# A change to a kernel

A Trainium2 kernel in raw Bass. Each change is traced through the code before it is run; then its result is given, and at the end why.

## The inputs

The reference program's inputs, by name, type and shape:

~~~text
x: float32 [8, 64, 128, 128]
L0_conv_ds_w3: float32 [4, 64, 64, 3, 3]
L0_conv_ds_b3: float32 [4, 64]
L0_conv_ds_w1: float32 [4, 64, 64]
L0_conv_ds_b1: float32 [4, 64]
L0_conv_kg_w1: float32 [8, 16]
L0_conv_kg_b1: float32 [8]
L0_conv_kg_w2: float32 [144, 8]
L0_conv_kg_b2: float32 [144]
L0_conv_lk_filter: float32 [16, 16, 13, 13]
L0_conv_fus_w: float32 [64, 64]
L0_conv_fus_b: float32 [64]
L0_conv_fin_w: float32 [64, 64]
L0_conv_fin_b: float32 [64]
L1_conv_w3: float32 [64, 64, 3, 3]
L1_conv_b3: float32 [64]
L1_conv_w5: float32 [64, 64, 5, 5]
L1_conv_b5: float32 [64]
L1_conv_wr: float32 [64, 10, 1, 1]
L1_conv_br: float32 [64]
~~~

## The kernel

This version passes the check below. Parts that the changes do not touch are left out, as marked.

~~~python
from contextlib import ExitStack
import numpy as np
import concourse.bass as bass
from concourse import mybir
F32 = mybir.dt.float32
F32R = mybir.dt.float32r
ALU = mybir.AluOpType
ACT = mybir.ActivationFunctionType
AX = mybir.AxisListType
P = 128
B, C, H, W = 8, 64, 128, 128
ATT = 16
NI = C - ATT
LK = 13
LEVELS = 4
EPS = 1e-5
NPAIR = H // 2
NPB, NCB = 7, 4
DYN = [(pb, cb) for pb in (2, 3, 4) for cb in (1, 2)]
ND = len(DYN)
NSTAT = NPB * NCB - ND
SIDE = {1: 64, 2: 32, 3: 16}
DIL = {1: 5, 2: 7, 3: 9}
def slot(dr, dc):
    return (dc // 2) * 4 + dr * 2 + dc % 2
def par(r):
    return slice((1 - r) * C, (2 - r) * C)
PIX = [(dr, dc) for dr in range(2) for dc in range(4)]
# ... lines 29 to 31 left out
    def start(self, image):
        self.base, self.n = self.per * image, 0
    def done(self, ins):
        ins.then_inc(self.sem, 1)
        self.n += 1
        assert self.n <= self.per
    def wait(self, eng):
        eng.wait_ge(self.sem, self.base + self.n)
    def at(self, eng, image, n):
        eng.wait_ge(self.sem, self.per * image + n)
def conv_kernel(nc, x, w3t, w1t, w1, b3, b1, kgw1t, kgb1, kgw2, kgb2, lkt, fus, fusb, fint, finb,
# ... lines 43 to 47 left out
    fs = nc.dram_tensor("features", (B, P, 4, NPAIR, 9), F32)
    cs = nc.dram_tensor("conv5_weights", (2, P, 15 * P), F32)
    with ExitStack() as ctx:
# ... lines 51 to 64 left out
        ps_main, ps_q = ps_all[:, 0:2, :], ps_all[:, 2:4, :]
# ... lines 66 to 73 left out
        lk_h = mb("lk_h", [P, NPB, NCB, P], F32R)
        lk_l = mb("lk_l", [P, NPB, NCB, P], F32R)
# ... lines 76 to 80 left out
        b1a = mb("b1a", [P, LEVELS])
        b3p = mb("b3p", [P, LEVELS])
# ... lines 83 to 99 left out
        kerr = mb("kerr", [P, 4, 9])
        stat = mb("stat", [P, 16, 6])
        rsum = mb("rsum", [P, 4])
# ... lines 103 to 110 left out
        def alone(eng):
            eng.sem_inc(passed, 1)
# ... lines 113 to 298 left out
        def product(pe, o, wh, wl, xh, xl, first, last):
            pe.matmul(o, wh, xh, start=first, stop=False, skip_group_check=True)
            pe.matmul(o, wh, xl, start=False, stop=False, skip_group_check=True)
            return pe.matmul(o, wl, xh, start=False, stop=last, skip_group_check=True)
        def large_filter(pe, o, fh, fl, p0, np_, nq, between):
            tiles = [(pb, cb) for pb in range(NPB) for cb in range(NCB) if (pb, cb) not in DYN] + DYN
            for k, (pb, cb) in enumerate(tiles):
# ... lines 306 to 308 left out
                mm = product(pe, o, lk_h[:, pb, cb, :], lk_l[:, pb, cb, :], fh[v], fl[v],
                             k == 0, k == len(tiles) - 1)
            return mm
        def lk_mid(t):
            return t[:, 2:5, 1:3, :].rearrange("p b c m -> p b (c m)")
        def dynamic_tiles(dve, steps, ker, hi, lo):
# ... lines 315 to 317 left out
            steps.done(dve.tensor_reduce(dcoef[:, :], dtap[:, :, :], AX.X, ALU.add))
# ... lines 319 to 330 left out
        DSTEPS = 6
# ... lines 332 to 345 left out
        GSTEPS = 6
        def group_mean_pe(pe, steps, image, s_avg):
            steps.at(pe, image, 1)
            pe.matmul(ps_gs[:, 0:1], gav[:, :], small[:, 0:1], start=True, stop=True,
                      skip_group_check=True).then_inc(s_avg, 1)
        def group_var_pe(pe, steps, image, s_avg):
            steps.at(pe, image, 4)
            pe.matmul(ps_gs[:, 1:2], gav[:, :], small[:, 3:4], start=True, stop=True,
                      skip_group_check=True).then_inc(s_avg, 1)
        def group_stats_act(act, steps, image, s_root):
            steps.at(act, image, 5)
            act.activation(small[:, 5:6], small[:, 4:5], ACT.Sqrt).then_inc(s_root, 1)
        def chain_pooled(pe, image, parts, s_sum, s_chain):
            if s_sum is not None:
                s_sum.at(pe, image, s_sum.per)
            k = 0
            for lv, n in parts:
                mm = pe.matmul(ps_chain[0:ATT, k:k + n], w1a[:, lv, :], rsum[:, k:k + n], start=(k == 0),
                               stop=True, skip_group_check=True)
                k += n
            mm.then_inc(s_chain, 1)
        def chain_hidden(pe, image, n, nparts, s_pooled, s_chain):
            pe.wait_ge(s_pooled, nparts * (image + 1))
            alone(pe)
            pe.matmul(ps_chain[0:ATT // 2, 8:8 + n], kg1[:, :], pooled[:, 0:n], start=True, stop=True,
                      skip_group_check=True).then_inc(s_chain, 1)
        def chain_taps(pe, image, n, s_hdn, s_chain):
            pe.wait_ge(s_hdn, image + 1)
            for t in range(9):
                mm = pe.matmul(ps_chain[:, 16 + n * t:16 + n * t + n], kg2[:, t, :], hdn[:, 0:n],
                               start=(t == 0), stop=True, skip_group_check=True)
            mm.then_inc(s_chain, 1)
        def chain_pooled_dve(dve, image, parts, s_pooled, s_chain):
            dve.wait_ge(s_chain, 3 * image + 1)
            k = 0
            for lv, n in parts:
                side = SIDE.get(lv, H)
                dve.tensor_scalar(pooled[:, k:k + n], ps_chain[0:ATT, k:k + n], 1.0 / (side * side),
                                  b1a[0:ATT, lv:lv + 1], ALU.mult, ALU.add).then_inc(s_pooled, 1)
                k += n
        def chain_taps_dve(dve, image, n, s_chain, s_ker):
            dve.wait_ge(s_chain, 3 * image + 3)
            dve.tensor_tensor(kerr[:, 0:n, :], ps_chain[:, 16:16 + 9 * n].rearrange("p (t k) -> p k t", k=n),
                              kb2[:, :].unsqueeze(1).to_broadcast([P, n, 9]), ALU.add).then_inc(s_ker, 1)
        def chain_act(act, image, n, s_chain, s_hdn):
            act.wait_ge(s_chain, 3 * image + 2)
            act.activation(hdn[:, 0:n], ps_chain[0:ATT // 2, 8:8 + n], ACT.Gelu, bias=kb1[:, 0:1]).then_inc(s_hdn, 1)
# ... lines 393 to 395 left out
        plen = {lv: SIDE[lv] + DIL[lv] + (SIDE[lv] + DIL[lv]) % 2 for lv in SIDE}
        p2 = sb("p2", [P, B, half[2], SIDE[2]], stack=st1)
        w3h = sb("w3h", [P, 3, 9, P], F32R, stack=st1)
        w3l = sb("w3l", [P, 3, 9, P], F32R, stack=st1)
        fa_h = sb("fa_h", [P, 3, 240], F32R, stack=st1)
        fa_l = sb("fa_l", [P, 3, 240], F32R, stack=st1)
        ga_h = sb("ga_h", [P, 8 * P + C], F32R, stack=st1)
        ga_l = sb("ga_l", [P, 8 * P + C], F32R, stack=st1)
# ... lines 404 to 412 left out
        with ExitStack() as st:
            def s1(name):
                return sem("p1_" + name, st)
            D1, S1, N1 = DIL[1], SIDE[1], half[1]
            NB1, NQ1 = N1 // 2, S1 // 4
            LEN1 = prow[1] * plen[1] + 2 * D1
            xc = sb("xc", [P, 2, 8, W], stack=st)
            pl1 = sb("pl1", [P, prow[1], S1], stack=st)
            nh = sb("nh1", [P, LEN1], F32R, stack=st)
            nl = sb("nl1", [P, LEN1], F32R, stack=st)
            rf = sb("rf1", [P, 2, 512], stack=st)
            rh = sb("rh1", [P, N1, S1 + 8], F32R, stack=st)
            rl = sb("rl1", [P, N1, S1 + 8], F32R, stack=st)
            fh = sb("fh1", [P, N1 + 6, NQ1 + 4], F32R, stack=st)
            fl = sb("fl1", [P, N1 + 6, NQ1 + 4], F32R, stack=st)
            z1 = sb("z1", [P, N1, S1], stack=st)
            lh = sb("lh1", [P, 512], F32R, stack=st)
            ll = sb("ll1", [P, 512], F32R, stack=st)
            rs = sb("rs1", [P, 4], stack=st)
            coef = sb("coef1", [P, 2], stack=st)
            zeros = sb("zeros1", [P, D1 * S1], stack=st)
            gst = sb("gst", [P, C], stack=st)
            stage = z1[:, :, :].rearrange("p a b -> p (a b)")[:, 0:9 * P].rearrange("p (t m) -> p t m", m=P)
            a_z = s1("a_z")
            a_ld = s1("a_ld")
            a_s = s1("a_s")
            a_p = s1("a_p")
            a_b = s1("a_b")
            a_g = s1("a_g")
# ... lines 442 to 448 stand in the diff
            bn_done = s1("bn_done")
            pl_done = s1("pl_done")
            p_acc = s1("p_acc")
            p2_done = s1("p2_done")
            halo = s1("halo")
            stats = Steps(s1("stats"), GSTEPS + 4)
            avg, root = s1("avg"), s1("root")
            n_f = s1("n_f")
            n_h = s1("n_h")
            n_l = s1("n_l")
            main = s1("main")
            mfree = s1("mfree")
            qful, qfree = s1("qful"), s1("qfree")
            r_h = s1("r_h")
            r_l = s1("r_l")
            f_h = s1("f_h")
            f_z = s1("f_z")
            sums = Steps(s1("sums"), 1)
            pooled_s, chain, hdn_s, ker_s = s1("pooled"), s1("chain"), s1("hdn"), s1("ker")
            dyn = Steps(s1("dyn"), DSTEPS)
            lk_f = s1("lk_f")
            l_h = s1("l_h")
            l_l = s1("l_l")
            zst = s1("zst")
            c_st = s1("c_st")
# ... lines 474 to 481 stand in the diff
                    sp.sem_inc(bn_done, 4)
                    sp.sem_inc(pl_done, 2)
                    sp.sem_inc(mfree, 2)
                    sp.sem_inc(qfree, 2)
                    sp.sem_inc(r_l, 2)
                    sp.sem_inc(l_l, 1)
                    sp.sem_inc(zst, 16)
                    def prep(i):
                        with sp.Fori(0, NX // 2) as t:
                            for h in range(2):
                                sp.wait_ge(bn_done, 2 * (NX * i + 2 * t + h + 1))
                                sp.wait_ge(pl_done, NX * i + 2 * t + h + 1)
# ... lines 494 to 497 left out
                        sp.wait_ge(pl_done, 2 + NX * (i + 1))
                        alone(sp)
                        sp.dma_start(pl1[0:C, D1 + N1:N1 + 2 * D1, :], pl1[C:P, D1:2 * D1, :]).then_inc(halo, 16)
                        sp.dma_start(pl1[C:P, 0:D1, :], pl1[0:C, N1:D1 + N1, :]).then_inc(halo, 16)
                    def store(i):
                        sp.wait_ge(qfree, 2 + Q * (i + 1))
                        alone(sp)
                        for r in range(2):
                            sp.dma_start(zs.ap()[i, :, N1 * r:N1 * r + N1, :],
                                         z1[r * C:r * C + C, :, :]).then_inc(zst, 16)
# ... lines 508 to 516 stand in the diff
                @block.gpsimd
                def _(pool):
                    def prep_chunk(i, c):
                        pool.wait_ge(xc_full[c % 2], 32 * (NX // 2 * i + c // 2 + 1))
                        v = xc[:, c % 2, :, :].rearrange("p (r a) (c b) -> p r a c b", a=2, b=2)
                        quad_sum(pool, pl1[:, D1 + 4 * c:D1 + 4 * c + 4, :], lambda a, b: v[:, :, a, :, b], p_acc,
                                 i * (2 * NX + 2) + 2 * c).then_inc(pl_done, 1)
                    def prep_rest(i):
                        pool.wait_ge(pl_done, 2 + NX * (i + 1))
                        v = pl1[:, D1:D1 + N1, :].rearrange("p (r a) (c b) -> p r a c b", a=2, b=2)
                        quad_sum(pool, p2[:, bass.ds(i, 1), :, :].rearrange("p i r c -> p (i r) c"),
                                 lambda a, b: v[:, :, a, :, b], p_acc, i * (2 * NX + 2) + 2 * NX).then_inc(p2_done, 1)
                    def norm(i):
                        for k, (r0, r1) in enumerate(pieces):
# ... lines 531 to 547 stand in the diff
                            pool.memset(t[0:C, 3:3 + N1, 1:2].bitcast(F32), 0.0).then_inc(f_z, 1)
# ... lines 549 to 559 stand in the diff
                        pool.memset(t[:, :, :].bitcast(F32), 0.0).then_inc(a_p, 1)
                    pool.memset(zeros[:, :], 0.0).then_inc(a_p, 1)
                    pool.wait_ge(a_p, 7)
                    for c in range(NX):
# ... lines 564 to 598 stand in the diff
                        else:
                            act.wait_ge(a_s, 2 * k)
                        for r in range(2):
                            hp = slice(r * C, r * C + C)
                            act.dma_start(stage[hp, :, hp], w3t[k + 1]).then_inc(a_ld, 16)
                    act.wait_ge(a_p, 7)
# ... lines 605 to 613 stand in the diff
                        dve.wait_ge(xc_full[c % 2], 32 * (NX // 2 * i + c // 2 + 1))
                        for e in range(2):
                            dve.bn_stats(stat[:, 2 * c + e, :],
                                         xc[:, c % 2, 4 * e:4 * e + 4, :].rearrange("p a b -> p (a b)")).then_inc(bn_done, 1)
                    def prep_rest(i):
                        dve.wait_ge(bn_done, 4 + 2 * NX * (i + 1))
                        alone(dve)
                        stats.start(i)
                        mean, rstd = gn0[:, bass.ds(i, 1), 0], gn0[:, bass.ds(i, 1), 1]
                        group_stats_dve(dve, stats, lambda v: dve.wait_ge(avg, v), lambda v: dve.wait_ge(root, v),
                                        i, stat[:, :, :].rearrange("p a b -> p (a b)"), mean, rstd)
                        k2 = float((H // S1) ** 2)
                        stats.done(dve.tensor_scalar(coef[:, 0:1], mean, k2, None, ALU.mult))
                        stats.done(dve.tensor_scalar(coef[:, 1:2], rstd, 1.0 / k2, None, ALU.mult))
                        stats.wait(dve)
                        for hf, r0 in ((0, 0), (1, D1 + N1)):
                            hp = slice(hf * C, hf * C + C)
                            stats.done(dve.tensor_scalar(pl1[hp, r0:r0 + D1, :].rearrange("p a b -> p (a b)"),
                                                         zeros[hp, :], coef[hp, 0:1], None, ALU.add))
                        stats.wait(dve)
                        dve.wait_ge(halo, 32 * (i + 1))
                        dve.wait_ge(p2_done, i + 1)
                    def norm(i, k):
                        r0, r1 = pieces[k]
# ... lines 638 to 693 stand in the diff
                    dve.memset(ga_h[:, :].bitcast(F32), 0.0).then_inc(a_b, 1)
                    dve.memset(ga_l[:, :].bitcast(F32), 0.0).then_inc(a_b, 1)
                    dve.wait_ge(a_b, 4)
                    n = 0
                    for k in range(3):
# ... lines 699 to 703 left out
                    for m in range(8):
                        o = slice(m * P + C, m * P + P)
                        dve.tensor_scalar(gst[:, :], gar[:, :], slm[:, m:m + 1], None, ALU.mult).then_inc(a_g, 1)
                        dve.wait_ge(a_g, n + 1)
                        dve.tensor_copy(ga_h[:, o], gst[:, :]).then_inc(a_g, 1)
                        dve.wait_ge(a_g, n + 2)
                        dve.tensor_tensor(ga_l[:, o], gst[:, :], ga_h[:, o].bitcast(F32),
# ... lines 711 to 714 left out
                    for k in range(3):
                        dve.wait_ge(a_ld, 32 * (k + 1))
                        dve.tensor_copy(w3h[:, k, :, :], stage).then_inc(a_s, 1)
                        dve.wait_ge(a_s, 2 * k + 1)
                        dve.tensor_tensor(w3l[:, k, :, :], stage, w3h[:, k, :, :].bitcast(F32),
                                          ALU.subtract).then_inc(a_s, 1)
                        for c in range(2 * k, 2 * k + 2 if k < 2 else NX):
                            prep_chunk(0, c)
                    dve.wait_ge(a_p, 7)
                    dve.wait_ge(a_s, 6)
# ... lines 725 to 796 stand in the diff
            def s1(name):
                return sem("pb_" + name, st)
            order = (3, 2)
            NB = {lv: half[lv] // 2 for lv in order}
            NQ = {lv: SIDE[lv] // 4 for lv in order}
            NBQ = {lv: 2 * NB[lv] * NQ[lv] for lv in order}
            LEN = {lv: prow[lv] * plen[lv] + 2 * DIL[lv] for lv in order}
            pl = {lv: sb(f"pl{lv}", [P, G, prow[lv], SIDE[lv]], stack=st) for lv in order}
            nh = {lv: sb(f"nh{lv}", [P, G, LEN[lv]], F32R, stack=st) for lv in order}
            nl = {lv: sb(f"nl{lv}", [P, G, LEN[lv]], F32R, stack=st) for lv in order}
            rh = {lv: sb(f"rh{lv}", [P, G, half[lv], SIDE[lv] + 8], F32R, stack=st) for lv in order}
            rl = {lv: sb(f"rl{lv}", [P, G, half[lv], SIDE[lv] + 8], F32R, stack=st) for lv in order}
            TOP = {2: 0, 3: half[2] + 3}
# ... lines 810 to 812 left out
            fh = {lv: fjh[:, :, TOP[lv]:TOP[lv] + half[lv] + 6, 0:NQ[lv] + 4] for lv in order}
            fl = {lv: fjl[:, :, TOP[lv]:TOP[lv] + half[lv] + 6, 0:NQ[lv] + 4] for lv in order}
            z = {lv: sb(f"z{lv}", [P, G, half[lv], SIDE[lv]], stack=st) for lv in order}
            lh = {lv: sb(f"lh{lv}", [P, G, NBQ[lv]], F32R, stack=st) for lv in order}
            ll = {lv: sb(f"ll{lv}", [P, G, NBQ[lv]], F32R, stack=st) for lv in order}
            dt_h = sb("dt_h", [P, G, ND, P], F32R, stack=st)
            dt_l = sb("dt_l", [P, G, ND, P], F32R, stack=st)
            rf = sb("rfb", [P, 2, 512], stack=st)
# ... lines 821 to 825 left out
            convs = [(3, None, ps_stat[:, 0:G * half[3] * SIDE[3]])] + [(2, j, ps_main[:, j, :]) for j in range(G)]
            relus = [(0, slice(j * 128, j * 128 + 128)) for j in range(G)] + [(1 - j, slice(0, 512)) for j in range(G)]
            rf_used = (0, 0, 0, G)
            QF, QY = NI1, NI1 + 4
            Q = QY + 16
            ps_j = ps_edge[:, 0:G * NJ * NQ[2]].rearrange("p (g n q) -> p g n q", g=G, q=NQ[2])
            ps_lk = {lv: ps_j[:, :, TOP[lv]:TOP[lv] + half[lv], 0:NQ[lv]] for lv in order}
# ... lines 833 to 841 left out
            n_h, n_l = s1("n_h"), s1("n_l")
            main = s1("main")
            mfree = s1("mfree")
            r_h = s1("r_h")
            r_l = s1("r_l")
            qful, qfree = s1("qful"), s1("qfree")
            f_h, f_z = s1("f_h"), s1("f_z")
            pooled_s, chain, hdn_s, ker_s = s1("pooled"), s1("chain"), s1("hdn"), s1("ker")
            dyn = Steps(s1("dyn"), NI1 * DSTEPS)
            z_up = s1("z_up")
            dt_f = s1("dt_f")
            lk_f = s1("lk_f")
            l_h = s1("l_h")
            l_l = s1("l_l")
            zst = s1("zst")
            def nview(a, lv):
                d, n, m = DIL[lv], prow[lv], plen[lv]
                return a[lv][:, :, d:d + n * m].rearrange("p g (r c) -> p g r c", c=m)[:, :, :, 0:SIDE[lv]]
            def tiles_of(k):
                if k == NI1 - 1:
                    return lk_mid(lk_h), lk_mid(lk_l)
                return (t[:, k % G, :, :].rearrange("p (b c) m -> p b (c m)", b=3) for t in (dt_h, dt_l))
            with nc.Block() as block:
                @block.sync
                def _(sp):
                    sp.sem_inc(mfree, 2 * G)
                    sp.sem_inc(r_l, 2 * G)
                    sp.sem_inc(qfree, 2)
                    sp.sem_inc(l_l, 2)
                    sp.sem_inc(zst, 16)
                    sp.sem_inc(z_up, 1)
                    def halos(g):
                        for k, lv in enumerate(order):
# ... lines 875 to 883 left out
                    def store(g):
                        sp.wait_ge(qfree, 2 + Q * (g + 1))
                        alone(sp)
                        for j in range(G):
                            for r in range(2):
                                sp.dma_start(zs2.ap()[G * g + j, :, half[2] * r:half[2] * r + half[2], :],
                                             z[2][r * C:r * C + C, j, :, :]).then_inc(zst, 16)
                    sp.wait_ge(zero, 2)
                    halos(0)
                    with sp.Fori(0, NG - 1) as g:
                        halos(g + 1)
                        store(g)
                    store(NG - 1)
                    sp.wait_ge(zst, 16 + 32 * G * NG)
                @block.gpsimd
                def _(pool):
# ... lines 900 to 903 left out
                    def norm(g):
                        for k, lv in enumerate(order):
                            pool.wait_ge(n_h, 2 * g + k + 1)
                            for j in range(G):
                                pool.tensor_tensor(nview(nl, lv)[:, j], pl[lv][:, j, :, :],
                                                   nview(nh, lv)[:, j].bitcast(F32), ALU.subtract).then_inc(n_l, 1)
                    def body(g, last):
                        for k, (lv, j) in enumerate(items):
                            pool.wait_ge(r_h, NI1 * g + k + 1)
                            s, (b, c) = SIDE[lv], relus[k]
                            pool.tensor_tensor(rl[lv][:, j, :, 2:2 + s],
                                               rf[:, b, c].rearrange("p (r c) -> p r c", c=s),
                                               rh[lv][:, j, :, 2:2 + s].bitcast(F32), ALU.subtract).then_inc(r_l, 1)
                        if not last:
                            pool.wait_ge(n_l, NI1 * (g + 1))
                            alone(pool)
                            sums3(g + 1)
                        pool.wait_ge(qfree, 2 + Q * g + QY)
                        alone(pool)
                        for lv in order:
                            n, q = half[lv], NQ[lv]
                            for t in (fh[lv], fl[lv]):
                                for j in range(G):
                                    pool.memset(t[0:C, j, 3:3 + n, 1:2].bitcast(F32), 0.0).then_inc(f_z, 1)
                                    pool.memset(t[C:P, j, 3:3 + n, 1 + q:2 + q].bitcast(F32), 0.0).then_inc(f_z, 1)
# ... lines 929 to 945 left out
                    def norm(g):
                        for k, lv in enumerate(order):
                            act.wait_ge(halo[lv], 32 * G * (g + 1))
                            for j in range(G):
                                ins = act.activation(nview(nh, lv)[:, j], pl[lv][:, j, :, :], ACT.Identity)
                            ins.then_inc(n_h, 1)
# ... lines 952 to 1149 left out
        kerr = mb("kerr_all", [P, B, 9])
        rsum = mb("rsum_all", [P, B])
        pooled = mb("pooled_all", [ATT, B])
        hdn = mb("hdn_all", [ATT // 2, B])
        NT = NPAIR // 8
# ... lines 1155 to 1266 left out
                    def store(i, t):
                        sp.wait_ge(x_o, 2 + 2 * (NT * i + t + 1))
                        alone(sp)
                        sp.dma_start(xs.ap()[i, :, 8 * t:8 * t + 8, :], xr[:, t % NS, :, :]).then_inc(x_st[t % NS], 16)
# ... lines 1271 to 1406 left out
                    def r_low(i, t):
                        n = NT * i + t
                        dve.wait_ge(r_f, n + 1)
                        dve.wait_ge(r_h, n + 1)
                        dve.tensor_tensor(rl[:, t % 2, :, 2:2 + W], rf[:, :, :], rh[:, t % 2, :, 2:2 + W].bitcast(F32),
                                          ALU.subtract).then_inc(r_l, 1)
# ... lines 1413 to 1591 left out
            dyn, d_h, d_l = Steps(sl("dyn"), 11), sl("d_h"), sl("d_l")
# ... lines 1593 to 1595 left out
            stats = Steps(sl("stats"), GSTEPS + 2)
# ... lines 1597 to 1624 left out
                    def features(n):
                        sp.wait_ge(r_d, 6 * n + 2)
                        alone(sp)
                        sp.wait_ge(v_l, 9 * n + 1)
                        alone(sp)
                        sp.wait_ge(e_d, 2 * n + 2)
                        alone(sp)
                        load_f(n + 1)
# ... lines 1633 to 1977 left out
                    def attention(a, c):
                        pe.wait_ge(l_l, 4 * a + c + 1)
                        for dc in range(4):
                            pe.wait_ge(qfree, 16 * a + 4 * c + dc + 1)
                            product(pe, ps_all[:, 3 + dc, :], ga_h[:, dc, :], ga_l[:, dc, :], lh[:, c % 2, :],
                                    ll[:, c % 2, :], True, True).then_inc(qful, 1)
# ... lines 1984 to 2018 left out
        GR = 4
        NV = NPAIR // (4 * GR)
        NG1 = B * NV
        NK = 6
# ... lines 2023 to 2087 left out
            vh = sb("vh", [P, 2, NK, GR, W + 4], F32R, stack=st)
            vl = sb("vl", [P, 2, NK, GR, W + 4], F32R, stack=st)
# ... lines 2090 to 2126 left out
                    def store(i, v):
                        sp.wait_ge(o_done, 4 + NV * i + v + 1)
                        alone(sp)
                        for r in range(2):
                            sp.dma_start(op[i, :, 4 * GR * v:4 * GR * (v + 1), r, :],
                                         ot[par(r), v % 2, :, :]).then_inc(stored[v % 2], 16)
# ... lines 2133 to 2355 left out
    for dr, dc in PIX:
# ... lines 2357 to 2400 left out
~~~

## The check

Each version is built for the chip and then run in the instruction-level simulator with its race detector on. The run must end, and the outputs must be finite and agree with the reference within bounds. A version can fail by a data race, a semaphore race, a deadlock, NaN or inf, wrong values, a read of memory that it has not written, or a refusal by the build. The simulator fills memory that was never written with NaN and refuses most reads of bytes that still belong to an earlier tile.

## Change 1, to the kernel above

~~~diff
--- before.py
+++ after.py
@@ -442,7 +442,7 @@
             NA_G = 3 + 3 * 8
             NX = 8
             NCH = S1 // 16
-            QF, QL, QY = 3, 5, 6
+            QL, QY = 2, 6
             Q = QY + 8
             pieces = [(0, 8 + 2 * D1)] + [(8 * k + 2 * D1, 8 * k + 8 + 2 * D1) for k in range(1, NCH)]
             xc_full = [s1("xc_full0"), s1("xc_full1")]
@@ -474,8 +474,12 @@
             ps_lk = ps_edge
             def nview(a, r0, r1):
                 return a[:, D1:D1 + prow[1] * plen[1]].rearrange("p (r c) -> p r c", c=plen[1])[:, r0:r1, 0:S1]
-            def prep_at(k, last):
-                return [] if last else [(0, 1), (2, 3), (4,), ()][k]
+            def images(eng, body):
+                body(0, None, 1)
+                with eng.Fori(0, B - 2) as j:
+                    body(j + 1, j, j + 2)
+                body(B - 1, B - 2, None)
+                body(None, B - 1, None)
             with nc.Block() as block:
                 @block.sync
                 def _(sp):
@@ -508,9 +512,11 @@
                     for k, t in enumerate((c5_h, c5_l)):
                         sp.dma_start(cs.ap()[k], t[:, :, :, :].rearrange("p a b c -> p (a b c)").bitcast(F32)).then_inc(c_st, 16)
                     prep(0)
-                    with sp.Fori(0, B - 1) as i:
-                        prep(i + 1)
+                    prep(1)
+                    with sp.Fori(0, B - 2) as i:
+                        prep(i + 2)
                         store(i)
+                    store(B - 2)
                     store(B - 1)
                     sp.wait_ge(c_st, 32)
                     sp.wait_ge(zst, 16 + 32 * B)
@@ -531,17 +537,16 @@
                             pool.wait_ge(n_h, NCH * i + k + 1)
                             pool.tensor_tensor(nview(nl, r0, r1), pl1[:, r0:r1, :], nview(nh, r0, r1).bitcast(F32),
                                                ALU.subtract).then_inc(n_l, 1)
-                    def body(i, last):
-                        pool.wait_ge(n_l, NCH * (i + 1))
-                        alone(pool)
-                        for k in range(NCH):
-                            pool.wait_ge(r_h, NCH * i + k + 1)
-                            r = slice(8 * k, 8 * k + 8)
-                            pool.tensor_tensor(rl[:, r, 2:2 + S1],
-                                               rf[:, k % 2, :].rearrange("p (r c) -> p r c", c=S1),
-                                               rh[:, r, 2:2 + S1].bitcast(F32), ALU.subtract).then_inc(r_l, 1)
-                            for c in prep_at(k, last):
-                                prep_chunk(i + 1, c)
+                    def r_low(i, k):
+                        pool.wait_ge(r_h, NCH * i + k + 1)
+                        r = slice(8 * k, 8 * k + 8)
+                        pool.tensor_tensor(rl[:, r, 2:2 + S1], rf[:, k % 2, :].rearrange("p (r c) -> p r c", c=S1),
+                                           rh[:, r, 2:2 + S1].bitcast(F32), ALU.subtract).then_inc(r_l, 1)
+                    def outside(i, nxt):
+                        if nxt is None:
+                            pool.wait_ge(r_l, 2 + NCH * (i + 1))
+                        else:
+                            pool.wait_ge(n_l, NCH * (nxt + 1))
                         pool.wait_ge(qfree, 2 + Q * i + QL)
                         alone(pool)
                         for t in (fh, fl):
@@ -549,11 +554,25 @@
                             pool.memset(t[C:P, 3:3 + N1, 1 + NQ1:2 + NQ1].bitcast(F32), 0.0).then_inc(f_z, 1)
                         pool.wait_ge(f_z, 4 * (i + 1))
                         alone(pool)
-                        if not last:
-                            for c in range(NX - 3, NX):
-                                prep_chunk(i + 1, c)
-                            prep_rest(i + 1)
-                            norm(i + 1)
+                    def body(i, prev, nxt):
+                        if i is None:
+                            return
+                        pool.wait_ge(n_l, NCH * (i + 1))
+                        alone(pool)
+                        r_low(i, 0)
+                        if nxt is not None:
+                            prep_chunk(nxt, 0)
+                            prep_chunk(nxt, 1)
+                        r_low(i, 1)
+                        if nxt is not None:
+                            for c in range(2, NX):
+                                prep_chunk(nxt, c)
+                            prep_rest(nxt)
+                        r_low(i, 2)
+                        r_low(i, 3)
+                        if nxt is not None:
+                            norm(nxt)
+                        outside(i, nxt)
                     for t in (nh, nl):
                         pool.memset(t[:, :].bitcast(F32), 0.0).then_inc(a_p, 1)
                     for t in (rh, rl, fh, fl):
@@ -564,35 +583,45 @@
                         prep_chunk(0, c)
                     prep_rest(0)
                     norm(0)
-                    with pool.Fori(0, B - 1) as i:
-                        body(i, False)
-                    body(B - 1, True)
+                    images(pool, body)
                 @block.scalar
                 def _(act):
                     def norm(i, k):
                         r0, r1 = pieces[k]
                         act.wait_ge(n_f, NCH * i + k + 1)
                         act.activation(nview(nh, r0, r1), pl1[:, r0:r1, :], ACT.Identity).then_inc(n_h, 1)
-                    def body(i, last):
-                        for k in range(NCH):
-                            act.wait_ge(main, NCH * i + k + 1)
-                            act.wait_ge(r_l, NCH * i + k + 1)
-                            act.activation(rf[:, k % 2, :], ps_main[:, k % 2, :], ACT.Relu,
-                                           bias=b3p[:, 1:2], accum_out=rs[:, k:k + 1]).then_inc(mfree, 1)
-                        for hf in range(2):
-                            act.wait_ge(qful, Q * i + QF + hf + 1)
-                            p0 = 3 + NB1 * hf
-                            ps = ps_q[:, 1 - hf, 0:NB1 * (NQ1 + 2)].rearrange("p (n q) -> p n q", q=NQ1 + 2)
-                            act.activation(fh[:, p0:p0 + NB1, 1:NQ1 + 2], ps[:, :, 0:NQ1 + 1], ACT.Identity,
-                                           bias=b1a[:, 1:2]).then_inc(f_h, 1)
-                        chain_act(act, i, 1, chain, hdn_s)
-                        if not last:
-                            group_stats_act(act, stats, i + 1, root)
-                        act.wait_ge(lk_f, i + 1)
-                        act.activation(lh[:, :], ps_lk[:, :], ACT.Identity).then_inc(l_h, 1)
-                        if not last:
+                    def relu(i, k):
+                        act.wait_ge(main, NCH * i + k + 1)
+                        act.wait_ge(r_l, NCH * i + k + 1)
+                        act.activation(rf[:, k % 2, :], ps_main[:, k % 2, :], ACT.Relu,
+                                       bias=b3p[:, 1:2], accum_out=rs[:, k:k + 1]).then_inc(mfree, 1)
+                    def features(i, hf):
+                        act.wait_ge(qful, Q * i + hf + 1)
+                        p0 = 3 + NB1 * hf
+                        ps = ps_q[:, hf, 0:NB1 * (NQ1 + 2)].rearrange("p (n q) -> p n q", q=NQ1 + 2)
+                        act.activation(fh[:, p0:p0 + NB1, 1:NQ1 + 2], ps[:, :, 0:NQ1 + 1], ACT.Identity,
+                                       bias=b1a[:, 1:2]).then_inc(f_h, 1)
+                    def body(i, prev, nxt):
+                        if i is not None:
+                            relu(i, 0)
+                        if prev is not None:
+                            chain_act(act, prev, 1, chain, hdn_s)
+                        if i is not None:
+                            relu(i, 1)
+                            relu(i, 2)
+                        if nxt is not None:
+                            group_stats_act(act, stats, nxt, root)
+                        if prev is not None:
+                            act.wait_ge(lk_f, prev + 1)
+                            act.activation(lh[:, :], ps_lk[:, :], ACT.Identity).then_inc(l_h, 1)
+                        if i is not None:
+                            relu(i, 3)
+                        if nxt is not None:
                             for k in range(NCH):
-                                norm(i + 1, k)
+                                norm(nxt, k)
+                        if i is not None:
+                            for hf in range(2):
+                                features(i, hf)
                     for k in range(3):
                         if k == 0:
                             act.wait_ge(a_z, 1)
@@ -605,9 +634,7 @@
                     group_stats_act(act, stats, 0, root)
                     for k in range(NCH):
                         norm(0, k)
-                    with act.Fori(0, B - 1) as i:
-                        body(i, False)
-                    body(B - 1, True)
+                    images(act, body)
                 @block.vector
                 def _(dve):
                     def prep_chunk(i, c):
@@ -638,56 +665,72 @@
                         dve.tensor_scalar(pl1[:, r0:r1, :], pl1[:, r0:r1, :], coef[:, 0:1], coef[:, 1:2],
                                           ALU.subtract, ALU.mult).then_inc(n_f, 1)
                     def plain(i, k):
-                        u = k if k < 3 else QL
+                        u = QL + k
                         dve.wait_ge(qful, Q * i + u + 1)
                         dve.tensor_copy(z1[:, 8 * k:8 * k + 8, :].rearrange("p a b -> p (a b)"),
                                         ps_q[:, u % 2, :]).then_inc(qfree, 1)
-                    def body(i, last):
-                        for k in range(NCH):
-                            dve.wait_ge(mfree, 2 + NCH * i + k + 1)
-                            dve.tensor_copy(rh[:, 8 * k:8 * k + 8, 2:2 + S1],
-                                            rf[:, k % 2, :].rearrange("p (r c) -> p r c", c=S1)).then_inc(r_h, 1)
-                            for c in prep_at(k, last):
-                                prep_chunk(i + 1, c)
-                        sums.start(i)
-                        sums.done(dve.tensor_reduce(rsum[:, 0:1], rs[:, :], AX.X, ALU.add))
-                        dve.wait_ge(zst, 16 + 32 * i)
-                        for k in range(3):
-                            plain(i, k)
-                        for hf in range(2):
-                            dve.wait_ge(f_h, 2 * i + hf + 1)
-                            p0 = 3 + NB1 * hf
-                            ps = ps_q[:, 1 - hf, 0:NB1 * (NQ1 + 2)].rearrange("p (n q) -> p n q", q=NQ1 + 2)
-                            dve.scalar_tensor_tensor(fl[:, p0:p0 + NB1, 1:NQ1 + 2], ps[:, :, 0:NQ1 + 1],
-                                                     b1a[:, 1:2], fh[:, p0:p0 + NB1, 1:NQ1 + 2].bitcast(F32),
-                                                     ALU.add, ALU.subtract).then_inc(qfree, 1)
-                        chain_pooled_dve(dve, i, ((1, 1),), pooled_s, chain)
-                        if not last:
-                            for c in range(NX - 3, NX):
-                                prep_chunk(i + 1, c)
-                        chain_taps_dve(dve, i, 1, chain, ker_s)
-                        dve.wait_ge(ker_s, i + 1)
-                        dyn.start(i)
-                        dynamic_tiles(dve, dyn, kerr[:, 0, :], lk_mid(lk_h), lk_mid(lk_l))
-                        if not last:
-                            dve.wait_ge(n_l, NCH * (i + 1))
-                            alone(dve)
-                            prep_rest(i + 1)
-                        dve.wait_ge(l_h, i + 1)
-                        dve.tensor_tensor(ll[:, :], ps_lk[:, :], lh[:, :].bitcast(F32), ALU.subtract).then_inc(l_l, 1)
-                        plain(i, 3)
-                        if not last:
-                            norm(i + 1, 0)
-                            norm(i + 1, 1)
-                        for p, (dr, dc) in enumerate(PIX):
-                            dve.wait_ge(qful, Q * i + QY + p + 1)
-                            if p == 0:
-                                dve.wait_ge(qfree, 2 + Q * i + QY)
-                            v = z1[:, dr::2, dc::4]
-                            dve.tensor_tensor(v, v, ps_q[:, p % 2, 0:NB1 * NQ1].rearrange("p (n q) -> p n q", q=NQ1),
-                                              ALU.add).then_inc(qfree, 1)
-                            if p < 2 and not last:
-                                norm(i + 1, 2 + p)
+                    def r_high(i, k):
+                        dve.wait_ge(mfree, 2 + NCH * i + k + 1)
+                        dve.tensor_copy(rh[:, 8 * k:8 * k + 8, 2:2 + S1],
+                                        rf[:, k % 2, :].rearrange("p (r c) -> p r c", c=S1)).then_inc(r_h, 1)
+                    def features(i, hf):
+                        dve.wait_ge(f_h, 2 * i + hf + 1)
+                        p0 = 3 + NB1 * hf
+                        ps = ps_q[:, hf, 0:NB1 * (NQ1 + 2)].rearrange("p (n q) -> p n q", q=NQ1 + 2)
+                        dve.scalar_tensor_tensor(fl[:, p0:p0 + NB1, 1:NQ1 + 2], ps[:, :, 0:NQ1 + 1],
+                                                 b1a[:, 1:2], fh[:, p0:p0 + NB1, 1:NQ1 + 2].bitcast(F32),
+                                                 ALU.add, ALU.subtract).then_inc(qfree, 1)
+                    def add_attention(i, p):
+                        dr, dc = PIX[p]
+                        dve.wait_ge(qful, Q * i + QY + p + 1)
+                        if p == 0:
+                            dve.wait_ge(qfree, 2 + Q * i + QY)
+                        v = z1[:, dr::2, dc::4]
+                        dve.tensor_tensor(v, v, ps_q[:, p % 2, 0:NB1 * NQ1].rearrange("p (n q) -> p n q", q=NQ1),
+                                          ALU.add).then_inc(qfree, 1)
+                    def body(i, prev, nxt):
+                        if prev is not None:
+                            chain_pooled_dve(dve, prev, ((1, 1),), pooled_s, chain)
+                        if i is not None:
+                            r_high(i, 0)
+                        if nxt is not None:
+                            prep_chunk(nxt, 0)
+                            prep_chunk(nxt, 1)
+                        if i is not None:
+                            r_high(i, 1)
+                        if prev is not None:
+                            chain_taps_dve(dve, prev, 1, chain, ker_s)
+                            dve.wait_ge(ker_s, prev + 1)
+                            dyn.start(prev)
+                            dynamic_tiles(dve, dyn, kerr[:, 0, :], lk_mid(lk_h), lk_mid(lk_l))
+                        if nxt is not None:
+                            for c in range(2, NX):
+                                prep_chunk(nxt, c)
+                        if i is not None:
+                            r_high(i, 2)
+                        if nxt is not None:
+                            prep_rest(nxt)
+                        if prev is not None:
+                            dve.wait_ge(l_h, prev + 1)
+                            dve.tensor_tensor(ll[:, :], ps_lk[:, :], lh[:, :].bitcast(F32),
+                                              ALU.subtract).then_inc(l_l, 1)
+                        if i is not None:
+                            r_high(i, 3)
+                            sums.start(i)
+                            sums.done(dve.tensor_reduce(rsum[:, 0:1], rs[:, :], AX.X, ALU.add))
+                        if nxt is not None:
+                            norm(nxt, 0)
+                        for p in range(8):
+                            if prev is not None:
+                                add_attention(prev, p)
+                            if nxt is not None and p in (1, 3, 5):
+                                norm(nxt, (p + 1) // 2)
+                        if i is not None:
+                            for hf in range(2):
+                                features(i, hf)
+                            dve.wait_ge(zst, 16 + 32 * i)
+                            for k in range(NCH):
+                                plain(i, k)
                     dve.memset(stage, 0.0).then_inc(a_z, 1)
                     dve.memset(fa_h[:, :, :].bitcast(F32), 0.0).then_inc(a_b, 1)
                     dve.memset(fa_l[:, :, :].bitcast(F32), 0.0).then_inc(a_b, 1)
@@ -725,72 +768,90 @@
                     prep_rest(0)
                     for k in range(NCH):
                         norm(0, k)
-                    with dve.Fori(0, B - 1) as i:
-                        body(i, False)
-                    body(B - 1, True)
+                    images(dve, body)
                 @block.tensor
                 def _(pe):
                     def plain(i, k):
-                        u = k if k < 3 else QL
-                        pe.wait_ge(r_l, 2 + NCH * i + k + 1)
+                        u = QL + k
                         pe.wait_ge(qfree, Q * i + u + 1)
                         v = (slice(None), slice(8 * k, 8 * k + 8), slice(2, 2 + S1))
                         product(pe, ps_q[:, u % 2, :].rearrange("p (r c) -> p r c", c=S1), idt_h[:, 0, :],
                                 idt_l[:, 0, :], rh[v], rl[v], True, True).then_inc(qful, 1)
-                    def body(i, last):
-                        for k in range(NCH):
-                            pe.wait_ge(n_l, NCH * i + k + 1)
-                            pe.wait_ge(mfree, NCH * i + k + 1)
-                            for t in range(9):
-                                o0 = (8 * k + (t // 3) * D1) * plen[1] + (t % 3) * D1
-                                vh, vl = (a[:, o0:o0 + 8 * plen[1]].rearrange("p (r c) -> p r c", c=plen[1])
-                                          [:, :, 0:S1] for a in (nh, nl))
-                                mm = product(pe, ps_main[:, k % 2, :].rearrange("p (r c) -> p r c", c=S1),
-                                             w3h[:, 0, t, :], w3l[:, 0, t, :], vh, vl, t == 0, t == 8)
-                            mm.then_inc(main, 1)
-                        for k in range(3):
-                            plain(i, k)
+                    def conv(i, k):
+                        pe.wait_ge(n_l, NCH * i + k + 1)
+                        pe.wait_ge(mfree, NCH * i + k + 1)
+                        for t in range(9):
+                            o0 = (8 * k + (t // 3) * D1) * plen[1] + (t % 3) * D1
+                            vh, vl = (a[:, o0:o0 + 8 * plen[1]].rearrange("p (r c) -> p r c", c=plen[1])
+                                      [:, :, 0:S1] for a in (nh, nl))
+                            mm = product(pe, ps_main[:, k % 2, :].rearrange("p (r c) -> p r c", c=S1),
+                                         w3h[:, 0, t, :], w3l[:, 0, t, :], vh, vl, t == 0, t == 8)
+                        mm.then_inc(main, 1)
+                    def pointwise(i):
                         pe.wait_ge(r_l, 2 + NCH * (i + 1))
-                        chain_pooled(pe, i, ((1, 1),), sums, chain)
-                        pe.wait_ge(qfree, Q * i + QF + 2)
+                        pe.wait_ge(qfree, Q * i + 2)
                         for j, (dr, dc) in enumerate(PIX):
                             a = 112 - ATT * slot(dr, dc)
                             for hf in range(2):
                                 v = (slice(hf * C, hf * C + C), slice(dr, None, 2), slice(dc, dc + 4 * NQ1 + 5, 4))
                                 w = (v[0], 0, slice(a, a + P))
-                                mm = product(pe, ps_q[:, 1 - hf, 0:NB1 * (NQ1 + 2)].rearrange("p (n q) -> p n q", q=NQ1 + 2),
+                                mm = product(pe, ps_q[:, hf, 0:NB1 * (NQ1 + 2)].rearrange("p (n q) -> p n q", q=NQ1 + 2),
                                              fa_h[w], fa_l[w], rh[v], rl[v], j == 0, j == 7)
                                 if j == 7:
                                     mm.then_inc(qful, 1)
-                        pe.wait_ge(f_z, 4 * (i + 1))
-                        pe.wait_ge(l_l, i + 1)
-                        between = {4: lambda: chain_hidden(pe, i, 1, 1, pooled_s, chain),
-                                   10: lambda: chain_taps(pe, i, 1, hdn_s, chain),
-                                   NSTAT: lambda: dyn.at(pe, i, DSTEPS)}
-                        if not last:
-                            between[NSTAT + 1] = lambda: group_mean_pe(pe, stats, i + 1, avg)
-                            between[NSTAT + 4] = lambda: group_var_pe(pe, stats, i + 1, avg)
-                        large_filter(pe, ps_lk[:, :].rearrange("p (n q) -> p n q", q=NQ1), fh, fl, 0, N1, NQ1,
-                                     between).then_inc(lk_f, 1)
-                        plain(i, 3)
-                        pe.wait_ge(l_l, i + 2)
-                        for p, (dr, dc) in enumerate(PIX):
-                            pe.wait_ge(qfree, Q * i + QY + p + 1)
-                            o = ps_q[:, p % 2, 0:NB1 * NQ1]
-                            for hf in range(2):
-                                g = slice(slot(dr, dc) * P + C * (1 - hf), slot(dr, dc) * P + C * (1 - hf) + P)
-                                m = slice(hf * NB1 * NQ1, (hf + 1) * NB1 * NQ1)
-                                mm = product(pe, o, ga_h[:, g], ga_l[:, g], lh[:, m], ll[:, m], hf == 0, hf == 1)
-                            mm.then_inc(qful, 1)
+                    def attention(i, p):
+                        dr, dc = PIX[p]
+                        if p == 0:
+                            pe.wait_ge(l_l, i + 2)
+                        pe.wait_ge(qfree, Q * i + QY + p + 1)
+                        o = ps_q[:, p % 2, 0:NB1 * NQ1]
+                        for hf in range(2):
+                            g = slice(slot(dr, dc) * P + C * (1 - hf), slot(dr, dc) * P + C * (1 - hf) + P)
+                            m = slice(hf * NB1 * NQ1, (hf + 1) * NB1 * NQ1)
+                            mm = product(pe, o, ga_h[:, g], ga_l[:, g], lh[:, m], ll[:, m], hf == 0, hf == 1)
+                        mm.then_inc(qful, 1)
+                    def body(i, prev, nxt):
+                        def before_dynamic():
+                            if i is not None:
+                                conv(i, 2)
+                            dyn.at(pe, prev, DSTEPS)
+                        if i is not None:
+                            conv(i, 0)
+                        if prev is not None:
+                            chain_hidden(pe, prev, 1, 1, pooled_s, chain)
+                        if i is not None:
+                            conv(i, 1)
+                        if prev is not None:
+                            chain_taps(pe, prev, 1, hdn_s, chain)
+                            pe.wait_ge(f_z, 4 * (prev + 1))
+                            pe.wait_ge(l_l, prev + 1)
+                            between = {NSTAT: before_dynamic}
+                            if nxt is not None:
+                                between[NSTAT + 1] = lambda: group_mean_pe(pe, stats, nxt, avg)
+                                between[NSTAT + 4] = lambda: group_var_pe(pe, stats, nxt, avg)
+                            large_filter(pe, ps_lk[:, :].rearrange("p (n q) -> p n q", q=NQ1), fh, fl, 0, N1, NQ1,
+                                         between).then_inc(lk_f, 1)
+                        else:
+                            conv(i, 2)
+                            group_mean_pe(pe, stats, nxt, avg)
+                            group_var_pe(pe, stats, nxt, avg)
+                        if i is not None:
+                            conv(i, 3)
+                        if prev is not None:
+                            for p in range(8):
+                                attention(prev, p)
+                        if i is not None:
+                            pointwise(i)
+                            for k in range(NCH):
+                                plain(i, k)
+                            chain_pooled(pe, i, ((1, 1),), sums, chain)
                     pe.wait_ge(a_s, 6)
                     pe.wait_ge(a_b, 7)
                     pe.wait_ge(a_g, NA_G)
                     pe.wait_ge(a_p, 7)
                     group_mean_pe(pe, stats, 0, avg)
                     group_var_pe(pe, stats, 0, avg)
-                    with pe.Fori(0, B - 1) as i:
-                        body(i, False)
-                    body(B - 1, True)
+                    images(pe, body)
         G = 2
         NG = B // G
         with ExitStack() as st:
~~~

### Trace

1. Hunks in order.
- Constants: QF is dropped, QL goes from 5 to 2, QY stays 6, Q stays 14.
- `prep_at` is replaced by `images`: body(0,None,1), six trips body(j+1,j,j+2), body(7,6,None), body(None,7,None).
- sync: prep(0), prep(1), then prep(i+2) and store(i); store(6) and store(7) follow.
- gpsimd: body split into `r_low`, `outside`, prep of nxt, norm (pl1, rl, fh, fl, f_z).
- scalar: relu, chain_act(prev), lh(prev), norm(nxt), features (ps_q bank is now hf).
- vector: same stagger; the wait `dve.wait_ge(n_l, NCH * (i + 1))` before prep_rest is gone; plain follows features.
- tensor: conv, chain and large filter of prev, attention(prev), pointwise(i), plain(i), chain_pooled(i).

2. ps_q numbering. Per image the uses are pointwise u=0,1, plain u=2..5, attention u=6..13. PE issues pointwise(0), plain(0), then in the next trip attention(0), pointwise(1), so qful runs 1,2 / 3..6 / 7..14 / 15,16. This matches `Q * i + hf + 1`, `Q * i + u + 1` and `Q * i + QY + p + 1`. Banks are u%2: hf, (2+k)%2, p%2, consistent on all three engines. qfree starts at 2; `pe.wait_ge(qfree, Q * i + 2)` for i=1 is 16 = 2+14, so image 0 is wholly freed. Plain u=2 needs 14i+3, which is features 0 done. No bank gets a second writer early.

3. Does the missing r_l wait in plain matter? pointwise(i) waits `r_l >= 2 + NCH * (i + 1)` just before it on the same engine, covering all of rh and rl.

4. Is rh overwritten while PE still reads image i-1? r_high(i,0) waits mfree 4i+3, so relu(i,0), so main 4i+1, so conv(i,0), which PE issues after plain(i-1). The Trainium skill's tensor engine page says matmuls start and complete in program order, so the reads are over. rl follows through r_h. rs is rewritten by relu(i,0), behind the same conv, which is behind chain_pooled(i-1) and its wait on sums.

5. fh and fl. ACT features(i) waits qful 14i+1, issued after large_filter(i-1) on PE. DVE fl follows f_h. Pool zeroes edges after qfree 2+14i+2, both features done, and PE waits f_z 4(prev+1) before the filter. Next features come behind that f_z through PE. Ordered on each side.

6. The removed n_l wait is the serious suspicion. prep_rest(nxt) writes pl1 rows 0..4 on the lower half and rows 37..41 on the upper half. With D1=5 and NCH=4, the last piece is rows 34..41, read for image i by ACT norm(i,3) and Pool norm(i,3). conv(i,2) only proves n_l 4i+3, so by itself it does not cover piece 3. But DVE has run r_high(i,2), which waits mfree 4i+5: relu(i,2). That relu waits r_l 4i+3, meaning r_low(i,0) has completed. Pool issued r_low(i,0) after `pool.wait_ge(n_l, NCH * (i + 1))`, so piece 3 is read, and Pool's own read followed ACT's n_h. For i=0: mfree 5, r_l 3, n_l 4. The order survives transitively.

7. Other pl1 writers. Pool's prep_chunk(nxt) is behind that same n_l wait. The halo DMAs wait pl_done 2+8(nxt+1), thus Pool's chunk 7. DVE norm(nxt,0) is after halo and p2_done. nh is overwritten by ACT norm(nxt) only after relu(i,3), which waits main 4i+4, all convs read; nl follows n_h.

8. Filter tiles, ps_edge, lh. dynamic_tiles(prev) rewrites the six DYN tiles after chain 3prev+3; chain_taps(prev) comes on PE after large_filter(prev-1). The filter's static tiles are outside pb 2..4, cb 1..2. ps_edge waits l_l prev+1 (initial 1), attention waits prev+2. ACT writes lh after lk_f(prev+1), behind attention(prev-1) on PE.

9. Chain counts: pooled(i)=3i+1 ends trip i; hidden and taps 3i+2, 3i+3 come in trip i+1 before pooled(i+1). Should ps_chain and ps_gs share a bank (declarations left out), group_mean follows dyn.at, hence the tap read. chain_pooled follows sums(i), hence prep_rest(nxt)'s reads. In trip 0 there is no chain yet. conv(i,2) inside the open filter group writes ps_main, another bank, so its start flag leaves the filter's bits alone.

10. Deadlock, middle trip (i=3, prev=2, nxt=4). PE conv(3,0), hidden needs pooled, which DVE does first. ACT relu 0, chain_act; PE conv 1, taps; DVE r_high 0, chunks 0 and 1, r_high 1, taps, dynamic. PE static tiles, conv(3,2), then dyn.at. DVE chunks 2..7 run with Pool's, which follow r_low(3,1). ACT relu(3,2) needs main 15 and r_l 15, that is r_low(3,0); met. DVE prep_rest(4) gets avg from PE, root from ACT (after relu 2), halo from SP, p2_done from Pool before r_low(3,2). Then lk_f, lh, ll; conv(3,3); relu(3,3) needs r_l 16, r_low(3,1). ACT norm(4,3) needs n_f after add_attention(2,5), which needs only PE and DVE. features(3) come after. No cycle.

11. Stores. DVE before plain(3) waits zst 16+96 = 112, stores 0..2. SP does prep(4), then store(2), which needs qfree 2+42, add_attention(2,7) just above on DVE. Trip i=7 needs 240 = 16+7*32: store(6) after the loop. store(7) follows body(None,7,None). z1 is thus stored before plain overwrites it.

12. xc, last trips. SP's chunk n waits bn_done 2(n+1) and pl_done n+1 with initials 4 and 2, two slots, chunk order unchanged. body(7,6,None) skips nxt work; PE's mean and var lambdas are not made. body(None,7,None) makes no conv, and Pool returns with f_z already 32. The else branch runs only with nxt=1.

13. New operands: the instructions are moved, with only the bank index and image expressions (j+2) altered; engines and memories stay as they were. The large_filter callback lines are left out; keys are still tile numbers mapped to callables.

14. Weighing: no fault was met. The riskiest access is DVE's edge write to pl1 in prep_rest(nxt) without its own n_l wait; it is closed by `pool.wait_ge(n_l, NCH * (i + 1))` ahead of r_low(i,0), carried through r_l and mfree to r_high(i,2). The forecast is a pass.

Verdict before the run: it passes the check (chance of passing: 86 in 100).

### Result

The version passed the check. It also gave the right result on a Trainium2 chip.

## Why change 1 passed

A near version failed with a data race:

~~~text
RaceCondition: Serialization hazard (Pool instruction with Q7 core 4 writing SBUF partitions 64-79 then Pool instruction with Q7 core 0 writing SBUF partitions 64-79): the earlier instruction is Pool instruction #136 and engine Pool is only synchronized with Pool instructions through #132 when the current instruction issues; two Q7 cores both reading, or both writing, the same 16 SBUF partitions at the same time can corrupt data and hang the Pool engine (seen on trn2 hardware). Make the Pool engine wait for the earlier instruction's completion before it issues the current one.
Earlier instruction:
[cut]
~~~

From that version to this one:

~~~diff
--- before.py
+++ after.py
@@ -543,5 +543,9 @@
                         pool.tensor_tensor(rl[:, r, 2:2 + S1], rf[:, k % 2, :].rearrange("p (r c) -> p r c", c=S1),
                                            rh[:, r, 2:2 + S1].bitcast(F32), ALU.subtract).then_inc(r_l, 1)
-                    def outside(i):
+                    def outside(i, nxt):
+                        if nxt is None:
+                            pool.wait_ge(r_l, 2 + NCH * (i + 1))
+                        else:
+                            pool.wait_ge(n_l, NCH * (nxt + 1))
                         pool.wait_ge(qfree, 2 + Q * i + QL)
                         alone(pool)
@@ -569,5 +573,5 @@
                         if nxt is not None:
                             norm(nxt)
-                        outside(i)
+                        outside(i, nxt)
                     for t in (nh, nl):
                         pool.memset(t[:, :].bitcast(F32), 0.0).then_inc(a_p, 1)
~~~

The place most likely to break is `outside`. The change moves `norm(nxt)` ahead of the edge memsets on Pool. Its subtract into `nl` has no partition slice in the printed lines, so core 4 serves partitions 64-79. The memset of `t[C:P, 3:3 + N1, 1 + NQ1:2 + NQ1]` starts at 64, so there core 0 serves 64-79. Consecutive Pool instructions do not hold the cores together (GPSIMD page). The rule about two cores on the same 16 partitions comes from the message.

The line that keeps it right is `pool.wait_ge(n_l, NCH * (nxt + 1))`: for nxt=1 it waits for 8, the last subtract of that image.

The near version lacks it, and its message fits. Pool is synchronized through #132 and the earlier instruction is #136; the gap of four matches the four subtracts of `norm`, so the pair is likely the last subtract and the `t[C:P]` memset. The qfree wait reaches only to `r_low`, through `pointwise` and its r_l wait. So the r_l arm for nxt None repeats an order already there, while the n_l arm decides.

In the starting kernel `norm(i + 1)` stood after the memsets and their `f_z` wait, and that qfree wait covered the subtracts into `rl`.

The trace in hindsight. The outcome was right, but the deciding place was not examined. Step 5 checks the memsets only against the features' writes and the filter's reads of `fh` and `fl`, and step 14 names the `pl1` edge write as the riskiest access. No step compares Pool's cores in `norm(nxt)` and in the half-partition memsets, or mentions the n_l wait inside `outside`.

Step 9 has false words: "In trip 0 there is no chain yet". `body(0, None, 1)` on PE ends with `chain_pooled` for image 0; what is true is that none precedes the group means there. The other numbers recount correctly, among them mfree 4i+5, r_l 4i+3 and zst 112 and 240.

Step 6 uses an N1 of 32, that is `half[1]`, and the definition of `half` is left out; step 9 leans on left-out bank declarations for `ps_edge`, `ps_chain` and `ps_gs`. The pass leaves the checker with no complaint there.

To carry over. When a reorder puts a full-partition Pool instruction ahead of a Pool instruction starting at partition 64, check that Pool waits on the earlier one's own completion, since cores are counted from the start partition.
